# A change to a kernel

A Trainium2 kernel in raw Bass. Each change is traced through the code before it is run; then its result is given, and at the end why.

## The inputs

From the reference program:

~~~python
kernel_name = 'mk_gnn_ffn_d2_gnn_r8_30ad30'
~~~

The reference program's inputs, by name, type and shape:

~~~text
x: float32 [6250, 256]
src: int32 [100000]
dst: int32 [100000]
L0_gnn_W: float32 [256, 256]
L0_gnn_a_l: float32 [1, 4, 64]
L0_gnn_a_r: float32 [1, 4, 64]
L0_ffn_Wr: float32 [256, 8]
L0_ffn_br: float32 [8]
L0_ffn_W1: float32 [8, 256, 512]
L0_ffn_b1: float32 [8, 512]
L0_ffn_W2: float32 [8, 512, 256]
L0_ffn_b2: float32 [8, 256]
L0_ffn_gamma: float32 [256]
L0_ffn_beta: float32 [256]
L1_gnn_W1: float32 [512, 256]
L1_gnn_g1: float32 [512]
L1_gnn_b1: float32 [512]
L1_gnn_W2: float32 [256, 512]
L1_gnn_g2: float32 [256]
L1_gnn_b2: float32 [256]
L1_ffn_gate_w: float32 [256, 8]
L1_ffn_gate_b: float32 [8]
L1_ffn_w1: float32 [8, 256, 1024]
L1_ffn_b1: float32 [8, 1024]
L1_ffn_w2: float32 [8, 1024, 256]
L1_ffn_b2: float32 [8, 256]
~~~

## The kernel

This version passes the check below. Parts that the changes do not touch are left out, as marked.

~~~python
from contextlib import ExitStack
import concourse.bass as bass
from concourse import mybir
ALU = mybir.AluOpType
ACT = mybir.ActivationFunctionType
AX = mybir.AxisListType
F32 = mybir.dt.float32
F16 = mybir.dt.float16
BF16 = mybir.dt.bfloat16
I32 = mybir.dt.int32
P = 128
N = 6250
D = 256
TILES = 49
# ... lines 15 to 19 left out
EP, EC = P, 782
SHORT = E - (EP - 1) * EC
PADDED = EC - SHORT
ET = 880
PAIR_BITS = 8
PAIR = 1 << PAIR_BITS
PAIRS = ET // 2
TD = 832
HALF = ET // 2
QUAD = 4
QUADS = 4
RING = QUADS * QUAD
DONE = 16 * QUAD
# ... lines 33 to 37 left out
FIRST = EC // BATCH - LATER
# ... lines 39 to 43 left out
OCTS = ET // OCT
# ... lines 45 to 48 left out
CODES = 16
KEYS = 12 + CODES
LOCALS = (ET + P - 1) // P
LAST_LOCAL = ET - (LOCALS - 1) * P
# ... lines 53 to 59 left out
assert 0 < SHORT <= EC and (E + TILES * (PAIR - 1)) // PAIR <= PAIRS and ET % RING == 0
# ... lines 61 to 70 left out
def setup(nc, c, ctx):
    sb = lambda name, shape, dt: ctx.enter_context(nc.sbuf_tensor(name, shape, dt))
    c.iota = sb("iota", [P, ET], F32)
    c.iota16 = sb("iota16", [P, ET], F16)
# ... lines 75 to 80 left out
    c.zeros = sb("zeros", [P, EC], F32)
    c.zeros16 = sb("zeros16", [P, HALF], F16)
# ... lines 83 to 85 left out
    with nc.Block() as block:
        @block.gpsimd
        def _(pool):
            nc.gpsimd.iota(c.iota[:, :], [[1, ET]], base=0, channel_multiplier=0,
                           allow_small_or_imprecise_dtypes=True).then_inc(made, 1)
            nc.gpsimd.iota(c.iota16[:, :], [[1, ET]], base=0, channel_multiplier=0,
# ... lines 92 to 99 left out
        def _(dve):
            dve.wait_ge(made, 7)
            dve.tensor_scalar(c.ident[:, :], c.iota[:, 0:P], c.pidx[:, 0:1], None, ALU.is_equal)
            dve.tensor_scalar(c.ident16[:, :], c.iota[:, 0:P], c.pidx[:, 0:1], None, ALU.is_equal)
# ... lines 104 to 125 left out
                body(t - lag, (t - lag) % u, (t - lag) // u)
def stepped(eng, stages, total, u):
    whole = total // u * u
    for t in range(u):
        for lag, body in stages:
            if t >= lag:
                body(t - lag, (t - lag) % u, (t - lag) // u)
    with eng.Fori(1, total // u) as i:
        for k in range(u):
            for lag, body in stages:
                body(i * u + (k - lag), (k - lag) % u, i - 1 if k < lag else i)
    for t in range(whole, total + max(lag for lag, _ in stages)):
        for lag, body in stages:
            if t - lag < total:
                body(t - lag, (t - lag) % u, (t - lag) // u)
def sort_edges(nc, c, x, src, dst):
    c.phase = "sort"
    sem = lambda name: nc_sem(nc, c, name)
    trio = c.trio
    place_ready, onehot, paid, spread, placed, unpacked = (
        sem(s) for s in "place_ready onehot paid spread placed unpacked".split())
    cleared, emptied_table, positioned, copied, passed, padded, beyond = (
# ... lines 148 to 154 stand in the diff
        {t: sem(f"{s}_{t}") for t in ("dst", "src")}
        for s in ("split totalled summed based ended table masked scanned picked usedhit "
                  "pos_whole").split())
    tailed, offset, diagonal, shifted = (
# ... lines 159 to 165 stand in the diff
        sb = lambda name, shape, dt: ctx.enter_context(nc.sbuf_tensor(f"sort_{name}", shape, dt))
        ps = lambda name, shape: ctx.enter_context(nc.psum_tensor(f"sort_{name}", shape, F32))
        keys = {t: sb(f"key_{t}", [EP, EC], I32) for t in ("src", "dst")}
        others = {t: sb(f"oth_{t}", [EP, EC], I32) for t in ("src", "dst")}
        tmp_i = sb("tmp_i", [EP, EC], I32)
        pay1, pay2 = sb("pay1", [EP, EC], F32), sb("pay2", [EP, EC], F32)
        hi16 = {t: sb(f"hi16_{t}", [EP, EC], F16) for t in ("src", "dst")}
        both16 = {t: sb(f"both16_{t}", [EP, EC], F16) for t in ("src", "dst")}
        shift = {t: sb(f"shift_{t}", [EP, EC], I32) for t in ("src", "dst")}
        masks = sb("masks", [EP, 2 * BOTH, EC], F16)
        tail, tail_i = sb("tail", [EP, BOTH], F32), sb("tail_i", [EP, BOTH, 2], I32)
        off_i, off_parts = sb("off_i", [EP, 2, 2 * BOTH], I32), sb("off_parts", [EP, 2 * BOTH, 2], F32)
        diag = sb("diag", [EP, 4, 2, EP], F16)
# ... lines 179 to 185 stand in the diff
        nt, inc = (sb(n, [P, TILES], F32) for n in ("nt", "inc"))
        off = sb("off", [P, 2 * BOTH], F32)
        col_i, col_f, endc = sb("col_i", [TILES, 2], I32), sb("col_f", [TILES, 1], F32), sb("endc", [TILES, 1], F32)
# ... lines 189 to 195 stand in the diff
        codes = room[:, 0:ET * CODES].bitcast(BF16).rearrange("p (t f) -> p t f", f=CODES)
# ... lines 197 to 202 stand in the diff
        ps_pos = ps("pos", [P, 2, 512])
        block = ctx.enter_context(nc.Block())
        halves = lambda t: t.rearrange("p (a b) -> p a b", a=2)
        @block.sync
        def _(sp):
            sp.wait_ge(padded, 4)
            for t, (key, other) in (("dst", (dst, src)), ("src", (src, dst))):
                for to, of in ((keys[t], key), (others[t], other)):
                    sp.dma_start(to[0:EP - 1, :], of[0:(EP - 1) * EC].rearrange("(p c) -> p c", p=EP - 1)
                                 ).then_inc(loaded[t], 16)
                    sp.dma_start(to[EP - 1:EP, 0:SHORT], of[(EP - 1) * EC:E].rearrange("(p c) -> p c", p=1)
                                 ).then_inc(loaded[t], 16)
            sp.dma_start(c.x0[0:N, :], x[:, :]).then_inc(filled, 16)
            sp.dma_start(c.x0[N:NP, :], c.zeros[0:PADS, 0:D]).then_inc(filled, 16)
            sp.dma_start(c.slots_in[0:X1 * SLOTS, :].rearrange("(p r) d -> p r d", p=P),
                         c.zeros[:, 0:D].unsqueeze(1).broadcast_to([P, X1 * SLOTS // P, D])).then_inc(filled, 16)
            sp.wait_ge(cleared, 1)
            sp.dma_start(c.slots_dst[0:P * TD, :].rearrange("(p t) w -> p t w", p=P), back[:, :, :]
                         ).then_inc(emptied_table, 16)
            sp.wait_ge(evicted, 1)
            sp.dma_start(c.codes[:, :], codes[:, :, :].rearrange("p t f -> p (t f)")).then_inc(local_stored, 16)
            sp.wait_ge(evicted, 4)
            sp.dma_start(c.locals[0:(LOCALS - 1) * P, :].rearrange("(k t) p -> t k p", t=P),
                         local[:, 0:(LOCALS - 1) * P].rearrange("t (k p) -> t k p", p=P)).then_inc(local_stored, 16)
            sp.dma_start(c.locals[(LOCALS - 1) * P:ET, :], local[0:LAST_LOCAL, (LOCALS - 1) * P:LOCALS * P]
                         ).then_inc(local_stored, 16)
            sp.wait_ge(local_stored, 48)
            sp.wait_ge(filled, 48)
        @block.gpsimd
        def _(pool):
            for t in ("dst", "src"):
                pool.memset(keys[t][:, SHORT:EC], NP + P).then_inc(padded, 1)
                pool.memset(others[t][:, SHORT:EC], 0).then_inc(padded, 1)
# ... lines 236 to 253 left out
                    batch(i, s)
            for s in range(FIRST % 4):
                pool.wait_ge(sent[s], (FIRST // 4) * (16 * B))
                batch(FIRST // 4, s)
            for s in range(4):
                pool.wait_ge(sent[s], 16 * B * (FIRST // 4 + (s < FIRST % 4)))
        bits = {"dst": 7, "src": PAIR_BITS}
        runs = {"dst": TD, "src": PAIRS}
        ranks = {"dst": ps_pos, "src": accs[0]}
        steps = {"dst": [0], "src": [0]}
        def stepper(t):
            n = steps[t]
            def step(ins):
                ins.then_inc(split[t], 1)
                n[0] += 1
                dve_of[0].wait_ge(split[t], n[0])
            return step
        dve_of = [None]
        def dve_keys(dve, t):
            step = stepper(t)
            key, oth = keys[t], others[t]
            dve.wait_ge(loaded[t], 64)
# ... lines 276 to 289 stand in the diff
                step(dve.tensor_copy(plo[:, :], key[:, :]))
                step(dve.tensor_scalar(tmp_i[:, :], oth[:, :], 7, None, ALU.bitwise_and))
                step(dve.tensor_scalar(oth[:, :], oth[:, :], 3, None, ALU.arith_shift_right))
                step(dve.tensor_copy(pay2[:, :], oth[:, :]))
                step(dve.tensor_scalar(ptile[:, :], plo[:, :], 8.0, 8.0, ALU.mult, ALU.add))
                step(dve.tensor_tensor(pay1[:, :], ptile[:, :], tmp_i[:, :], ALU.add))
        def dve_rank(dve, t, first, last):
            def marks(q):
                if t == "src":
                    dve.wait_ge(shifted["dst"], 4 * q + 12)
                for b, one in ((2 * q, ONE), (2 * q + 1, SECOND)):
                    dve.tensor_scalar(masks[:, bass.ds(b, 1), :].rearrange("p a c -> p (a c)"), hi16[t][:, :],
                                      c.iota[0:EP, bass.ds(b, 1)], float(one), ALU.is_equal, ALU.mult
                                      ).then_inc(masked[t], 1)
            def both(q, k, more):
                dve.wait_ge(masked[t], 2 * q + 2)
                dve.wait_ge(tailed[t], q + 1)
                dve.wait_ge(picked[t], q + 1)
                dve.tensor_tensor_scan(cum[:, k, :], masks[:, bass.ds(2 * q, 1), :].rearrange("p a c -> p (a c)"),
                                       masks[:, bass.ds(2 * q + 1, 1), :].rearrange("p a c -> p (a c)"), 0.0,
                                       ALU.add, ALU.add).then_inc(scanned[t], 1)
                if more:
                    marks(q + 1)
                dve.wait_ge(scanned[t], q + 1)
                dve.tensor_copy(tail[:, bass.ds(q, 1)], cum[:, k, EC - 1:EC]).then_inc(tailed[t], 1)
                dve.wait_ge(usedhit[t], q + 1)
                dve.scalar_tensor_tensor(out=hit[:, k, :], in0=both16[t][:, :], scalar=c.iota[0:EP, bass.ds(q, 1)],
                                         in1=cum[:, k, :], op0=ALU.is_equal, op1=ALU.mult).then_inc(picked[t], 1)
# ... lines 318 to 326 left out
        def dve_offsets(dve, t, bucket_of):
            step = stepper(t)
            whole, many = float(1 << bits[t]), runs[t]
# ... lines 330 to 356 left out
            dve.tensor_scalar(ge[:, 0:many], c.iota[0:TILES, 0:many], endc[:, 0:1], None, ALU.is_ge).then_inc(based[t], 1)
            dve.wait_ge(table[t], 1)
            if t == "dst":
                step(dve.tensor_copy(bucket_of[0:1, :].rearrange("p (a b) -> p a b", a=2), accs[0][0:1, :, 0:many // 2]))
# ... lines 361 to 364 left out
        def dve_positions(dve, t):
            step = stepper(t)
            key, oth = keys[t], others[t]
            dve.wait_ge(pos_whole[t], 1)
            step(dve.tensor_copy(halves(tmp_i[:, :]), ranks[t][0:EP, :, 0:HC]))
            step(dve.tensor_scalar(key[:, :], tmp_i[:, :], 2, 1023, ALU.arith_shift_right, ALU.bitwise_and))
            step(dve.tensor_scalar(tmp_i[:, :], tmp_i[:, :], 12, None, ALU.arith_shift_right))
            step(dve.tensor_tensor(tmp_i[:, :], tmp_i[:, :], key[:, :], ALU.subtract))
            step(dve.tensor_tensor(tmp_i[:, :], tmp_i[:, :], shift[t][:, :], ALU.mult))
            step(dve.tensor_tensor(key[:, :], key[:, :], tmp_i[:, :], ALU.add))
            dve.wait_ge(shifted[t], 2 * TILES + 10)
            step(dve.tensor_tensor(halves(tmp_i[:, :]), halves(key[:, :]), accs[1][0:EP, :, 0:HC], ALU.add))
            step(dve.tensor_scalar(key[:, :], tmp_i[:, :], 127, None, ALU.bitwise_and))
            lo, at = (plo, ptile) if t == "src" else (turn_lo, turn_at)
            step(dve.tensor_copy(lo[:, :], key[:, :]))
            step(dve.tensor_scalar(key[:, :], tmp_i[:, :], 7, None, ALU.arith_shift_right))
            step(dve.tensor_copy(at[:, :], key[:, :]))
# ... lines 382 to 385 left out
        @block.vector
        def _(dve):
            dve.memset(out_of[:, :], 0.0).then_inc(beyond, 1)
            dve.tensor_scalar(edge[:, :], c.pidx[:, :], float(EP - 1), None, ALU.is_equal).then_inc(beyond, 1)
            dve.wait_ge(beyond, 2)
            dve.tensor_scalar(out_of[:, HC - PADDED:HC], c.iota[:, 0:PADDED], float(P), float(ET * P + P - 1), ALU.mult,
                              ALU.add).then_inc(beyond, 1)
            dve.wait_ge(beyond, 3)
            dve.tensor_scalar(out_of[:, :], out_of[:, :], edge[:, 0:1], None, ALU.mult).then_inc(beyond, 1)
            dve_of[0] = dve
            dve.memset(off[:, :], 0.0).then_inc(beyond, 1)
            dve.wait_ge(beyond, 5)
            dve_keys(dve, "dst")
            dve_rank(dve, "dst", 0, BOTH - 1)
            dve_offsets(dve, "dst", c.buc_d)
            dve_keys(dve, "src")
            dve_rank(dve, "src", 0, MIDDLE)
            dve_positions(dve, "dst")
            dve_rank(dve, "src", MIDDLE, BOTH - 1)
            dve_offsets(dve, "src", c.buc_s)
            dve_positions(dve, "src")
            def factors(t, k, turn):
# ... lines 408 to 417 stand in the diff
                ins.then_inc(unpacked, 1)
                n[0] += 1
                dve.wait_ge(unpacked, n[0])
            dve.wait_ge(placed, 1)
            step(dve.tensor_copy(halves(u1[:, :]), accs[0][:, :, 0:HALF]))
            step(dve.tensor_scalar(u2[:, :], u1[:, :], 3, None, ALU.arith_shift_right))
            step(dve.tensor_scalar(c.loc_s[:, :], u2[:, :], -1.0, None, ALU.add))
            step(dve.tensor_scalar(u2[:, :], u1[:, :], 7, None, ALU.bitwise_and))
            step(dve.tensor_scalar(halves(u3[:, :]), accs[1][:, :, 0:HALF], -8.0, float(ZROW), ALU.mult, ALU.add))
            step(dve.tensor_tensor(c.idx_s[:, 0:ET], u3[:, :], u2[:, :], ALU.subtract))
            step(dve.tensor_copy(c.deg[:, :], psd[:, 0:TILES]))
            dve.sem_inc(local_ready, 1)
            fields = ((0, 4, 5, 3), (4, 4, 3, 3), (8, 8, 0, 7))
            step(dve.tensor_scalar(u2[:, :], u1[:, :], 3, None, ALU.arith_shift_right))
            step(dve.tensor_scalar(u2[:, :], u2[:, :], -1.0, None, ALU.add))
            for at, many, shift, low in fields:
                step(dve.tensor_scalar(u3[:, :], u2[:, :], shift, low, ALU.arith_shift_right, ALU.bitwise_and))
                step(dve.tensor_copy(field[:, :], u3[:, :]))
                step(dve.tensor_tensor(codes[:, :, at:at + many], field[:, :].unsqueeze(2).broadcast_to([P, ET, many]),
                                       c.iota[:, 0:many].unsqueeze(1).broadcast_to([P, ET, many]), ALU.is_equal))
            dve.sem_inc(evicted, 1)
            dve.wait_ge(turned, 1)
# ... lines 440 to 444 left out
            step(dve.tensor_scalar(c.idx_s[:, ET:ET + RING], u2[:, 0:RING], 0.0, None, ALU.mult))
        @block.scalar
        def _(act):
# ... lines 448 to 459 left out
            def pay(t, k, turn):
                act.wait_ge(place_ready, t + 1)
                act.wait_ge(spread, t + 1)
# ... lines 463 to 465 left out
            stepped(act, [(0, pay)], EC, U)
# ... lines 467 to 517 left out
        def _(pe):
# ... lines 519 to 532 left out
                for q in range(2):
                    for k in range(4):
                        add_offset(pe, "dst", 8 * i + 4 * q + k, k)
                    add_rank(pe, "src", 2 * i + q, q)
            add_offset(pe, "dst", TILES - 1, 0)
            whole_offsets(pe, "dst")
            with pe.Fori(TILES // 8, BOTH // 2) as i:
                add_rank(pe, "src", 2 * i, 0)
                add_rank(pe, "src", 2 * i + 1, 1)
            add_rank(pe, "src", BOTH - 1, 0)
            whole_ranks(pe, "src")
            totals(pe, "src")
            empty_offsets(pe, "src")
            with pe.Fori(0, TILES // 4) as i:
                for k in range(4):
                    add_offset(pe, "src", 4 * i + k, k)
            add_offset(pe, "src", TILES - 1, 0)
            whole_offsets(pe, "src")
            pe.sem_inc(spread, U)
            pe.wait_ge(onehot, 1)
            for acc in accs:
                for a in range(2):
# ... lines 555 to 560 stand in the diff
                    for a in range(2):
                        pe.matmul(acc[:, a, 0:HALF], l12[:, k, m, :], hot[:, k, a * HALF:(a + 1) * HALF],
                                  start=False, stop=False)
                pe.matmul(psd[:, 0:TILES], dlo[:, k, :], dhi[:, k, :], start=False, stop=False
                          ).then_inc(spread, 1)
            stepped(pe, [(0, place)], EC, U)
            for acc in accs:
                for a in range(2):
                    pe.matmul(acc[:, a, 0:HALF], c.zeros16[:, 0:P], c.zeros16[:, :], start=False, stop=True)
            pe.matmul(psd[:, 0:TILES], c.zeros16[:, 0:P], c.zeros16[:, 0:TILES], start=False,
                      stop=True).then_inc(placed, 1)
            pe.wait_ge(local_ready, 1)
            for k in range(LOCALS):
                n = min(P, ET - k * P)
                at = (k % 4) * P
                last = pe.transpose(ps_pos[0:n, k // 4, at:at + P], c.loc_s[:, k * P:k * P + n], c.ident[:, :])
            last.then_inc(turned, 1)
def normalise(dve, sem, rooted, g, x, out, st, mean, rstd, var, done=0):
    tmp = var
    n = [0]
    def step(ins):
        ins.then_inc(sem, 1)
        n[0] += 1
        dve.wait_ge(sem, done + n[0])
# ... lines 585 to 602 left out
def root(pool, c, sem, rooted, passed, g, rstd, var, done=0):
# ... lines 604 to 609 left out
def attention_tables(dve, c, wide, col, whole, five, tabled):
    n = [0]
    def step(ins):
        ins.then_inc(tabled, 1)
        n[0] += 1
        dve.wait_ge(tabled, n[0])
# ... lines 616 to 619 left out
    step(dve.tensor_tensor(c.other[:, :, 1:5, :], five[:, :, 1:5].unsqueeze(3).broadcast_to([P, OCTS, 4, 5]),
                           five[:, :, :].unsqueeze(2).broadcast_to([P, OCTS, 4, 5]), ALU.not_equal))
# ... lines 622 to 624 left out
    step(dve.tensor_scalar(c.owner[:, :, 1:5], five[0:TILES, :, 1:5], c.pidx[0:TILES, 0:1], None, ALU.is_equal))
    step(dve.tensor_copy(c.owner[:, :, 0], c.owner[:, :, 1]))
    step(dve.tensor_copy(whole[:, 0, :], c.iota[:, 0:P]))
    for k, (at, many, shift, low) in enumerate(((12, 4, 5, 3), (16, 4, 3, 3), (20, 8, 0, 7))):
        step(dve.tensor_scalar(whole[:, 1, :], whole[:, 0, :], shift, low, ALU.arith_shift_right, ALU.bitwise_and))
        step(dve.tensor_copy(wide[:, k, :], whole[:, 1, :]))
        step(dve.tensor_scalar(col[:, 0:1], c.pidx[:, :], -float(at), None, ALU.add))
        step(dve.tensor_scalar(col[:, 1:2], col[:, 0:1], 0.0, FAR, ALU.is_ge, ALU.mult))
        step(dve.tensor_scalar(col[:, 2:3], col[:, 0:1], float(many), None, ALU.is_lt))
        step(dve.tensor_tensor(col[:, 1:2], col[:, 1:2], col[:, 2:3], ALU.mult))
        step(dve.tensor_scalar(wide[:, k, :], wide[:, k, :], col[:, 0:1], col[:, 1:2], ALU.not_equal, ALU.mult))
    step(dve.tensor_tensor(wide[:, 3, :], wide[:, 0, :], wide[:, 1, :], ALU.add))
    step(dve.tensor_tensor(wide[:, 4, :], wide[:, 3, :], wide[:, 2, :], ALU.add))
# ... lines 638 to 641 left out
    for h in range(HEADS):
        step(dve.tensor_scalar(col[:, 5:6], col[:, 3:4], float(h), None, ALU.is_equal))
        step(dve.tensor_tensor(col[:, 6:7], col[:, 5:6], col[:, 4:5], ALU.mult))
        step(dve.tensor_scalar(c.sel[:, h, :], wide[:, 4, :], col[:, 6:7], None, ALU.add))
def project_heads(nc, c, W, a_l, a_r):
    c.phase = "heads"
    sem = lambda name: nc_sem(nc, c, name)
    wloaded, rooted, lnstep, normed, turned, xt_made, projected, evac, passed, pieced, cut, tabled = (
        sem(s) for s in "wloaded rooted lnstep normed turned xt_made projected evac passed pieced cut tabled".split())
    xin, stored = [sem("xin0"), sem("xin1")], [sem("stored0"), sem("stored1")]
    with ExitStack() as ctx:
        sb = lambda name, shape, dt: ctx.enter_context(nc.sbuf_tensor(f"heads_{name}", shape, dt))
# ... lines 654 to 662 left out
        wide, col = sb("wide", [P, 5, P], F32), sb("col", [P, 16], F32)
# ... lines 664 to 667 left out
        def _(sp):
            sp.dma_start(w[:, :, 0:D], W.rearrange("(k p) d -> p k d", p=P)).then_inc(wloaded, 16)
            for j, a in enumerate((a_l, a_r)):
                sp.dma_start(al[:, j, :], a.rearrange("a h d -> a (h d)").broadcast_to([P, D])).then_inc(wloaded, 16)
# ... lines 672 to 679 left out
        def _(dve):
            n = [0]
            def step(ins):
                ins.then_inc(lnstep, 1)
                n[0] += 1
                dve.wait_ge(lnstep, n[0])
            dve.sem_inc(normed, 2)
            attention_tables(dve, c, wide, col, whole, five, tabled)
# ... lines 688 to 695 left out
            def pieces(g, s):
# ... lines 697 to 699 left out
                if isinstance(g, int) and g == GROUPS - 1:
                    last = own[:, UNROLL - 1, :]
                    dve.tensor_scalar(bad[:, 0, :], c.valid[:, 0:1].broadcast_to([P, HEADS]), -FAR, FAR, ALU.mult, ALU.add
# ... lines 703 to 777 left out
def gather_rows(pool, few, table, ring, gathered, freed, copied, passed, total=ET):
    with pool.Fori(0, total // RING) as i:
        for h in range(QUADS):
            pool.wait_ge(copied, QUADS * i + h + 1)
            pool.wait_ge(freed, (QUADS * i + h) * QUAD + QUAD)
            pool.sem_inc(passed, 1)
            for k in range(QUAD):
                pool.indirect_dma_start(out=ring[:, QUAD * h + k, :], out_offset=None, in_=table[:, :],
                                        in_offset=bass.IndirectOffsetOnAxis(ap=few[:, h, k:k + 1], axis=0)
                                        ).then_inc(gathered[h], 16)
def first_indices(nc, idx, few, copied):
    for k in range(QUADS):
        nc.scalar.copy(few[:, k, :], idx[:, QUAD * k:QUAD * k + QUAD]).then_inc(copied, 1)
def next_indices(nc, act, idx, few, gathered, copied, q, k, turn_):
    act.wait_ge(gathered[k], DONE * turn_ + DONE)
    nc.scalar.copy(few[:, k, :], idx[:, bass.ds(q * QUAD + RING, QUAD)]).then_inc(copied, 1)
def one_hots(dve, c, local, oh, q, k, compare):
    return dve.tensor_tensor(oh[:, QUAD * k:QUAD * k + QUAD, :], c.iota[:, 0:P].unsqueeze(1).broadcast_to([P, QUAD, P]),
                             local[:, bass.ds(q * QUAD, QUAD)].unsqueeze(2).broadcast_to([P, QUAD, P]), compare)
def attend(nc, c):
    c.phase = "attend"
    W = HD + 1
    sem = lambda name: nc_sem(nc, c, name)
    (copied, passed, turned, evicted, spread, reduced, chain, chained, scaled, located, looked, scoring, scored,
     exped, weighed, oh_made, scattered, added, fallen, rescaled, tables, tabled) = (
        sem(s) for s in ("copied passed turned evicted spread reduced chain chained scaled located looked "
# ... lines 804 to 808 left out
    with ExitStack() as ctx:
        sb = lambda name, shape, dt: ctx.enter_context(nc.sbuf_tensor(f"attend_{name}", shape, dt))
# ... lines 811 to 813 left out
        line = sb("line", [P, 2, OCT * P], F16)
# ... lines 815 to 826 left out
        ps_key = ps("key", [P, OCT * P], BF16)
# ... lines 828 to 832 left out
        def _(sp):
            sp.sem_inc(located, 2)
            def codes(o, k, turn):
                sp.wait_ge(turned, o + 1)
                with nc.allow_non_contiguous_dma("sixteen numbers beside each row"):
                    sp.dma_start(row[:, slots(k), TW:RW].bitcast(BF16),
                                 c.codes[:, bass.ds(o * (OCT * CODES), OCT * CODES)].rearrange("p (t f) -> p t f", f=CODES)
                                 ).then_inc(coded[k], 16)
            def lines(o, k, turn):
                sp.wait_ge(located, o + 1)
                sp.dma_start(line[:, k % 2, :], c.locals[bass.ds(o * OCT, OCT), :].rearrange("(a t) p -> a (t p)", a=1)
                             .broadcast_to([P, OCT * P])).then_inc(lined[k % 2], 16)
            stepped(sp, [(0, codes), (1, lines)], OCTS, ROWS)
        @block.gpsimd
        def _(pool):
            pool.memset(keys[:, :, :], 0.0).then_inc(emptied, 1)
            def fetch(o, k, turn):
                pool.wait_ge(copied, o + 1)
                for h in range(2):
                    pool.wait_ge(weighed, o * OCT + QUAD * h + QUAD)
                    pool.sem_inc(passed, 1)
                    for m in range(QUAD * h, QUAD * h + QUAD):
# ... lines 855 to 859 left out
        def _(pe):
            pe.sem_inc(spread, 2 * ODD)
# ... lines 862 to 876 left out
            def turn_keys(o, k, turn):
                pe.wait_ge(coded[k], 16 * turn + 16)
                pe.wait_ge(evicted, o + 1)
                for h in range(2):
                    pe.wait_ge(gathered[2 * k + h], DONE * turn + DONE)
                    for m in range(QUAD * h, QUAD * h + QUAD):
# ... lines 883 to 885 left out
            def spread_pair(o, k, j):
# ... lines 887 to 891 left out
                last.then_inc(spread, 1)
            def spread_first(o, k, turn):
                pe.wait_ge(evicted, o + 2)
                spread_pair(o, k, 0)
            def look(o, k, turn):
# ... lines 897 to 911 left out
            def scatter_first(o, k, turn):
                pe.wait_ge(oh_made, o + 1)
                scatter_pair(o, k, 0)
            pair = lambda body, j: lambda o, k, turn: body(o, k, j)
# ... lines 916 to 919 left out
        def _(act):
# ... lines 921 to 926 left out
            def evict(o, k, turn):
                act.wait_ge(turned, o + 1 + ROWS)
                act.wait_ge(spread, o * ODD + ODD)
                nc.scalar.copy(keys[0:KEYS, k % 2, :], ps_key[0:KEYS, :]).then_inc(evicted, 1)
                if not isinstance(o, int) or o + ROWS < OCTS:
                    nc.scalar.copy(few[:, k, :], c.idx_s[:, bass.ds((o + ROWS) * OCT, OCT)]
                                   ).then_inc(copied, 1)
            def exponentials(o, k, turn):
# ... lines 935 to 938 left out
            def weigh(lo, hi):
                def body(o, k, turn):
# ... lines 941 to 947 left out
            def falls(o, k, turn):
# ... lines 949 to 952 left out
        def _(dve):
# ... lines 954 to 968 left out
            def reduce_pair(o, k, j):
                dve.wait_ge(spread, o * ODD + j + 2 * ODD + 1)
# ... lines 971 to 973 left out
            def follow(o, k, turn):
                dve.wait_ge(reduced, o * ODD + ODD + 2)
                dve.tensor_tensor(cand[:, :, :, :], pmax[:, k % 2].unsqueeze(2).broadcast_to([P, HEADS, 5, 5]),
                                  c.other[:, bass.ds(o, 1), :, :].broadcast_to([P, HEADS, 5, 5]), ALU.add
# ... lines 978 to 992 left out
            def locate(o, k, turn):
                dve.wait_ge(lined[k % 2], 32 * turn + 16 * (k // 2) + 16)
                dve.wait_ge(looked, o + 1)
                dve.tensor_scalar(oht[:, k % 2, :], line[:, k % 2, :], c.pidx[:, 0:1], None, ALU.is_equal
                                  ).then_inc(located, 1)
            def hots(o, k, turn):
                dve.wait_ge(scattered, o * ODD + ODD)
                dve.tensor_tensor(oh[:, OCT * (k % 2):OCT * (k % 2) + OCT, :],
                                  c.iota[:, 0:P].unsqueeze(1).broadcast_to([P, OCT, P]),
                                  c.loc_s[:, bass.ds(o * OCT, OCT)].unsqueeze(2).broadcast_to([P, OCT, P]), ALU.is_equal
                                  ).then_inc(oh_made, 1)
            def score(o, k, turn):
# ... lines 1005 to 1018 left out
            def find_first(o, k, turn):
                find(o, 0)
            def find_rest(o, k, turn):
                for j in range(1, ODD):
                    find(o, j)
            def rescale(o, k, turn):
# ... lines 1025 to 1027 left out
                dve.tensor_tensor(at, at, fall[:, k, 1, :].unsqueeze(2).broadcast_to([P, HEADS, W]), ALU.mult
# ... lines 1029 to 1036 left out
            pair = lambda body, j: lambda o, k, turn: body(o, k, j)
# ... lines 1038 to 1042 left out
def close_attention(nc, c):
    c.phase = "close"
    W = D + 4
    sem = lambda name: nc_sem(nc, c, name)
    rooted, lnstep, summed, normed, used, passed, counted, allsummed = (
        sem(s) for s in "rooted lnstep summed normed used passed counted allsummed".split())
    xin, stored = [sem("xin0"), sem("xin1")], [sem("stored0"), sem("stored1")]
    with ExitStack() as ctx:
        sb = lambda name, shape, dt: ctx.enter_context(nc.sbuf_tensor(f"close_{name}", shape, dt))
# ... lines 1052 to 1066 left out
        def _(dve):
            dve.sem_inc(summed, 2)
            def body(g, s, j):
# ... lines 1070 to 1075 left out
                dve.tensor_tensor(att, att, den[:, :, :].unsqueeze(3).broadcast_to([P, UNROLL, HEADS, HD]), ALU.mult
# ... lines 1077 to 1117 left out
def choose_experts(nc, c, Wr, br):
    c.phase = "choose"
    sem = lambda name: nc_sem(nc, c, name)
    loaded, step, given, expd = (sem(s) for s in "loaded step given expd".split())
    with ExitStack() as ctx:
        sb = lambda name, shape, dt: ctx.enter_context(nc.sbuf_tensor(f"choose_{name}", shape, dt))
# ... lines 1124 to 1130 left out
        def _(sp):
            sp.dma_start(wr[:, :, :], Wr.rearrange("(k p) e -> p k e", p=P)).then_inc(loaded, 16)
            sp.dma_start(brow[:, :], br.rearrange("(a e) -> a e", a=1).broadcast_to([P, X0])).then_inc(loaded, 16)
# ... lines 1134 to 1149 left out
        def _(dve):
# ... lines 1151 to 1173 left out
            for m in range(2):
# ... lines 1175 to 1178 left out
                do(dve.tensor_scalar(eq[:, :], c.iota[:, 0:X0], one[:, 4 + m:5 + m], 4.0, ALU.is_equal, ALU.mult))
# ... lines 1180 to 1187 left out
def experts0(nc, c, W1, b1, W2, b2, gamma, beta):
# ... lines 1189 to 1191 left out
    sem = lambda name: nc_sem(nc, c, name)
    (wloaded, wready, rooted, lnstep, turned, xt_made, hidden, gelued, mixed, emptied, passed, step, out, copied) = (
        sem(s) for s in ("wloaded wready rooted lnstep turned xt_made hidden gelued mixed emptied passed step "
                         "out copied").split())
    xin, stored = [sem("xin0"), sem("xin1")], [sem("stored0"), sem("stored1")]
    sent = [sem(f"sent{k}") for k in range(2)]
    with ExitStack() as ctx:
        sb = lambda name, shape, dt: ctx.enter_context(nc.sbuf_tensor(f"experts0_{name}", shape, dt))
# ... lines 1200 to 1215 left out
        def _(sp):
            for m in range(2):
# ... lines 1218 to 1220 left out
                with nc.allow_non_contiguous_dma("a bias, one element to a partition"):
                    sp.dma_start(b1s[:, m, :], b1[bass.ds(e, 1)].rearrange("a (k p) -> p (a k)", p=P)
                                 ).then_inc(wloaded, 16)
                sp.dma_start(b2s[:, m, :], b2[bass.ds(e, 1)].broadcast_to([P, D])).then_inc(wloaded, 16)
            for t, d in ((gam, gamma), (bet, beta)):
                sp.dma_start(t[:, :], d.rearrange("(a e) -> a e", a=1).broadcast_to([P, D])).then_inc(wloaded, 16)
# ... lines 1227 to 1311 left out
        def _(dve):
# ... lines 1313 to 1326 left out
            bias = b2s[:, 0:1, :].broadcast_to([P, UNROLL, D])
            wide = lambda t: t[:, :].unsqueeze(1).broadcast_to([P, UNROLL, D])
            def body(g, s, j):
# ... lines 1330 to 1340 left out
                dve.tensor_tensor(yo[:, s], yo[:, s], wide(gam), ALU.mult).then_inc(step, 1)
                dve.wait_ge(step, at + UNROLL + 2)
                dve.tensor_tensor(yo[:, s], yo[:, s], wide(bet), ALU.add).then_inc(step, 1)
# ... lines 1344 to 1348 left out
def prepare_conv(nc, c):
    c.phase = "prep"
    sem = lambda name: nc_sem(nc, c, name)
    rooted, lnstep, normed, passed, step, powd, returned, unpacked = (
        sem(s) for s in "rooted lnstep normed passed step powd returned unpacked".split())
    xin, stored = [sem("xin0"), sem("xin1")], [sem("stored0"), sem("stored1")]
    with ExitStack() as ctx:
        sb = lambda name, shape, dt: ctx.enter_context(nc.sbuf_tensor(f"prep_{name}", shape, dt))
# ... lines 1357 to 1385 left out
        def _(dve):
# ... lines 1387 to 1393 left out
            def body(g, s, j):
# ... lines 1395 to 1397 left out
                dis = c.dis[:, bass.ds(g * UNROLL, UNROLL)].unsqueeze(2).broadcast_to([P, UNROLL, D])
# ... lines 1399 to 1411 left out
def aggregate(nc, c, tag, table):
    c.phase = tag
    sem = lambda name: nc_sem(nc, c, name)
    copied, passed, oh_made, scattered, added = (sem(s) for s in "copied passed oh_made scattered added".split())
    gathered = [sem(f"gathered{k}") for k in range(QUADS)]
    with ExitStack() as ctx:
        few = ctx.enter_context(nc.sbuf_tensor(f"{tag}_few", [P, QUADS, QUAD], I32))
        sent = ctx.enter_context(nc.sbuf_tensor(f"{tag}_sent", [P, RING, D], F32))
        oh = ctx.enter_context(nc.sbuf_tensor(f"{tag}_oh", [P, RING, P], F32))
        ps_sum = ctx.enter_context(nc.psum_tensor(f"{tag}_sum", [P, 2 * QUAD, 512], F32))
# ... lines 1422 to 1426 left out
        def _(act):
            first_indices(nc, c.idx_d, few, copied)
            indices = lambda q, k, turn_: next_indices(nc, act, c.idx_d, few, gathered, copied, q, k, turn_)
            skewed(act, [(0, indices)], TD // QUAD, QUADS)
        @block.tensor
        def _(pe):
            pe.sem_inc(scattered, RING)
            def scatter(q, k, turn_):
                pe.wait_ge(oh_made, q + 1)
                pe.wait_ge(gathered[k], DONE * turn_ + DONE)
                for m in range(QUAD):
                    pe.wait_ge(added, q * QUAD + m + 1)
                    pe.matmul(ps_sum[:, QUAD * (k % 2) + m, 0:D], oh[:, QUAD * k + m, :], sent[:, QUAD * k + m, :],
                              start=True, stop=True).then_inc(scattered, 1)
            skewed(pe, [(0, scatter)], TD // QUAD, QUADS)
        @block.vector
        def _(dve):
            dve.sem_inc(added, 8)
            def hots(q, k, turn_):
                dve.wait_ge(scattered, q * QUAD + QUAD)
                one_hots(dve, c, c.loc_d, oh, q, k, ALU.is_equal).then_inc(oh_made, 1)
            def add(q, k, turn_):
                for m in range(QUAD):
                    tile = q * QUAD + m
# ... lines 1451 to 1454 left out
                    dve.tensor_tensor(here, here, ps_sum[:, QUAD * (k % 2) + m, 0:D], ALU.add).then_inc(added, 1)
            skewed(dve, [(0, hots), (1, add)], TD // QUAD, QUADS)
            dve.wait_ge(added, TD + 8)
def conv_hidden(nc, c, W1t, g1, b1, W2t):
# ... lines 1459 to 1463 left out
    sem = lambda name: nc_sem(nc, c, name)
    (wloaded, scaled, turned, xt_made, hidden, statted, kept, passed, step, rooted, relued, sent, emptied, out) = (
        sem(s) for s in ("wloaded scaled turned xt_made hidden statted kept passed step rooted relued sent emptied "
                         "out").split())
    stored = [sem("stored0"), sem("stored1")]
    with ExitStack() as ctx:
        sb = lambda name, shape, dt: ctx.enter_context(nc.sbuf_tensor(f"conv_{name}", shape, dt))
# ... lines 1471 to 1481 left out
        with nc.Block() as block:
            @block.sync
            def _(sp):
                sp.dma_start(w1[:, :, :], W1t.rearrange("(k p) f -> p k f", p=P)).then_inc(wloaded, 16)
                sp.dma_start(w2[:, :, :], W2t.rearrange("(k p) f -> p k f", p=P)).then_inc(wloaded, 16)
                with nc.allow_non_contiguous_dma("norm weights, one element to a partition"):
# ... lines 1488 to 1491 left out
            def _(dve):
                dve.sem_inc(turned, 14)
                def body(g, s, j):
                    acc = c.acc[:, bass.ds(g * (UNROLL * D), UNROLL * D)].rearrange("p (k d) -> p k d", d=D)
                    dis = c.dis[:, bass.ds(g * UNROLL, UNROLL)].unsqueeze(2).broadcast_to([P, UNROLL, D])
                    dve.wait_ge(turned, g * UNROLL + 14)
                    dve.tensor_tensor(ag[:, :, :], acc, dis, ALU.mult).then_inc(scaled, 1)
                    for m in range(2 * FC):
                        f, half = m // 2, m % 2
                        n = LAST if isinstance(g, int) and half else NH
# ... lines 1502 to 1615 left out
def close_conv(nc, c, g2, b2, gate_w, gate_b):
    c.phase = "closeconv"
    sem = lambda name: nc_sem(nc, c, name)
# ... lines 1619 to 1622 left out
    with ExitStack() as ctx:
        sb = lambda name, shape, dt: ctx.enter_context(nc.sbuf_tensor(f"closeconv_{name}", shape, dt))
# ... lines 1625 to 1631 left out
        with nc.Block() as block:
            @block.sync
            def _(sp):
                for t, d in ((gam, g2), (bet, b2), (gb, gate_b)):
                    sp.dma_start(t[:, :], d.rearrange("(a e) -> a e", a=1).broadcast_to([P, d.shape[0]])
# ... lines 1637 to 1640 left out
            def _(pe):
# ... lines 1642 to 1652 left out
                def add_squares(g, s, j):
                    pe.wait_ge(squared, g + 1)
                    for k in range(UNROLL):
                        real = vones if isinstance(g, int) and k == UNROLL - 1 else c.ones
# ... lines 1657 to 1667 left out
            def _(dve):
# ... lines 1669 to 1675 left out
                def scale(g, s, j):
                    dis = c.dis[:, bass.ds(g * UNROLL, UNROLL)].unsqueeze(2).broadcast_to([P, UNROLL, D])
# ... lines 1678 to 1682 left out
                wide = mean[:, :].unsqueeze(1).broadcast_to([P, UNROLL, D])
                def square(g, s, j):
                    dve.wait_ge(used, g + 1)
                    dve.tensor_tensor(view(g), view(g), wide, ALU.subtract).then_inc(done2, 1)
# ... lines 1687 to 1693 left out
                twice = c.ident[:, :].unsqueeze(1).broadcast_to([P, 2, P])
# ... lines 1695 to 1697 left out
                dve.tensor_tensor(halved(rstd), vcol[:, 2:4].unsqueeze(2).broadcast_to([P, 2, P]), twice, ALU.mult
# ... lines 1699 to 1720 left out
        def _(dve):
            dve.sem_inc(normed, 2)
            view = lambda g: c.acc[:, bass.ds(g * (UNROLL * D), UNROLL * D)].rearrange("p (k d) -> p k d", d=D)
            wide = lambda t: t[:, :].unsqueeze(1).broadcast_to([P, UNROLL, D])
            def body(g, s, j):
# ... lines 1726 to 1732 left out
                do(dve.tensor_tensor(x3[:, s], view(g), wide(gam), ALU.mult), 1)
                do(dve.tensor_tensor(x3[:, s], x3[:, s], wide(bet), ALU.add), 2)
# ... lines 1735 to 1741 left out
                dve.tensor_tensor(c.logit[:, bass.ds(g * (UNROLL * X1), UNROLL * X1)].rearrange("p (k e) -> p k e", e=X1),
                                  psg[:, s, 0:UNROLL * X1].rearrange("p (k e) -> p k e", e=X1),
                                  gb[:, :].unsqueeze(1).broadcast_to([P, UNROLL, X1]), ALU.add).then_inc(taken, 1)
# ... lines 1745 to 1783 left out
def route(nc, c):
    c.phase = "route"
    sem = lambda name: nc_sem(nc, c, name)
    step, given, peed = (sem(s) for s in "step given peed".split())
    T8 = TILES * X1
    with ExitStack() as ctx:
        sb = lambda name, shape, dt: ctx.enter_context(nc.sbuf_tensor(f"route_{name}", shape, dt))
        p, e, oh, inc, tot, before, tmp = (sb(n, [P, T8], F32) for n in "p e oh inc tot before tmp".split())
        mx, sm, pm, idx, pos, kept, to, node = (sb(n, [P, TILES], F32) for n in "mx sm pm idx pos kept to node".split())
# ... lines 1793 to 1796 left out
        w8 = lambda t: t[:, :].unsqueeze(2).broadcast_to([P, TILES, X1])
# ... lines 1798 to 1811 left out
        def _(dve):
# ... lines 1813 to 1826 left out
            eight = c.iota[:, 0:X1].unsqueeze(1).broadcast_to([P, TILES, X1])
# ... lines 1828 to 1830 left out
            do(dve.tensor_tensor(te(oh), w8(idx), eight, ALU.is_equal))
# ... lines 1832 to 1852 left out
            do(dve.tensor_tensor(to[:, :], pos[:, :], node[:, :], ALU.subtract))
            do(dve.tensor_tensor(to[:, :], to[:, :], kept[:, :], ALU.mult))
            do(dve.tensor_tensor(c.put[:, :], to[:, :], node[:, :], ALU.add))
def dispatch(nc, c):
    c.phase = "dispatch"
    sem = lambda name: nc_sem(nc, c, name)
    copied, passed, free = (sem(s) for s in "copied passed free".split())
    xin, sent = [sem("xin0"), sem("xin1")], [sem("sent0"), sem("sent1")]
    with ExitStack() as ctx:
        sb = lambda name, shape, dt: ctx.enter_context(nc.sbuf_tensor(f"dispatch_{name}", shape, dt))
# ... lines 1863 to 1872 left out
        def _(pool):
            pool.sem_inc(free, 2)
            def send(g, s, turn, before):
                pool.wait_ge(xin[s], 16 * turn + 16)
# ... lines 1877 to 1893 left out
def experts1(nc, c, w1, b1, w2, b2):
# ... lines 1895 to 1898 left out
    sem = lambda name: nc_sem(nc, c, name)
    (turned, xt_made, hidden, relued, mixed, emptied, wfree, yfree, passed) = (
        sem(s) for s in "turned xt_made hidden relued mixed emptied wfree yfree passed".split())
    loaded, stored = [sem("loaded0"), sem("loaded1")], [sem("stored0"), sem("stored1")]
    with ExitStack() as ctx:
        sb = lambda name, shape, dt: ctx.enter_context(nc.sbuf_tensor(f"experts1_{name}", shape, dt))
# ... lines 1905 to 1918 left out
        def _(sp):
            def load(e, s, j):
# ... lines 1921 to 1926 left out
                with nc.allow_non_contiguous_dma("a bias, one element to a partition"):
                    sp.dma_start(b1s[:, s, :], b1[one].rearrange("a (k p) -> p (a k)", p=P)).then_inc(loaded[s], 16)
                sp.dma_start(b2s[:, s, :], b2[one].broadcast_to([P, D])).then_inc(loaded[s], 16)
# ... lines 1930 to 2005 left out
def combine(nc, c, out):
    c.phase = "combine"
    BIG = 3.4028234663852886e38
    sem = lambda name: nc_sem(nc, c, name)
    copied, passed, summed, step, gated = (sem(s) for s in "copied passed summed step gated".split())
    xin, got, stored = ([sem(f"{n}0"), sem(f"{n}1")] for n in ("xin", "got", "stored"))
    with ExitStack() as ctx:
        sb = lambda name, shape, dt: ctx.enter_context(nc.sbuf_tensor(f"combine_{name}", shape, dt))
# ... lines 2014 to 2063 left out
        def _(act):
# ... lines 2065 to 2073 left out
            def store(g, s):
                act.wait_ge(summed, g + 3)
                if isinstance(g, int):
# ... lines 2077 to 2093 left out
def build(nc, a, out):
    c = Ctx()
    with ExitStack() as ctx:
# ... lines 2097 to 2099 left out
        sb = lambda name, shape, dt: ctx.enter_context(nc.sbuf_tensor(name, shape, dt))
        c.x0, c.x1, c.xn1, c.x2, c.xn2, c.x3, c.xn3, c.t_x = (
            dram(name, [NP, D]) for name in ("x0", "x1", "xn1", "x2", "xn2", "x3", "xn3", "t_x"))
        c.t_h, c.locals = dram("t_h", [NP, TW]), dram("locals", [ET, P], F16)
        c.codes = dram("codes", [P, ET * CODES], BF16)
        c.slots_in = dram("slots_in", [X1 * SLOTS + NP, D])
        c.slots_dst = dram("slots_dst", [P * TD + P + ET - TD, 2], I32)
# ... lines 2107 to 2113 left out
        with ExitStack() as early:
            c.trio = early.enter_context(nc.sbuf_tensor("trio", [EP, 3, EC], I32))
            with ExitStack() as att:
                sa = lambda name, shape, dt: att.enter_context(nc.sbuf_tensor(name, shape, dt))
                c.idx_s, c.loc_s, c.buc_s = sa("idx_s", [P, ET + RING], I32), sa("loc_s", [P, ET], F32), sa("buc_s", [1, PAIRS], I32)
# ... lines 2119 to 2170 left out
~~~

## The check

Each version is built for the chip and then run in the instruction-level simulator with its race detector on. The run must end, and the outputs must be finite and agree with the reference within bounds. A version can fail by a data race, a semaphore race, a deadlock, NaN or inf, wrong values, a read of memory that it has not written, or a refusal by the build. The simulator fills memory that was never written with NaN and refuses most reads of bytes that still belong to an earlier tile.

## Change 1, to the kernel above

~~~diff
--- before.py
+++ after.py
@@ -148,7 +148,7 @@
         sem(s) for s in "cleared emptied_table positioned copied passed padded beyond".split())
     local_ready, turned, evicted, local_stored = (
         sem(s) for s in "local_ready turned evicted local_stored".split())
-    filled = sem("filled")
+    filled, degreed = sem("filled"), sem("degreed")
     sent = [sem(f"sent{s}") for s in range(4)]
     loaded = {"dst": sem("loaded_dst"), "src": sem("loaded_src")}
     split, totalled, summed, based, ended, table, masked, scanned, picked, usedhit, pos_whole = (
@@ -159,7 +159,7 @@
         {t: sem(f"{s}_{t}") for t in ("dst", "src")}
         for s in "tailed offset diagonal shifted".split())
     given = sem("given")
-    U = 4
+    U = 8
     B = BATCH
     HC = EC // 2
     with ExitStack() as ctx:
@@ -179,7 +179,7 @@
         cum, hit = sb("cum", [EP, 2, EC], F32), sb("hit", [EP, 2, EC], F32)
         plo, ptile = sb("plo", [EP, EC], F32), sb("ptile", [EP, EC], F32)
         turn_lo, turn_at = sb("turn_lo", [EP, EC], F32), sb("turn_at", [EP, EC], F32)
-        dst_lo, dst_hi = sb("dst_lo", [EP, EC], F32), sb("dst_hi", [EP, EC], F32)
+        dst_lo, dst_hi = sb("dst_lo", [EP, EC + QUAD], F16), sb("dst_hi", [EP, EC + QUAD], F16)
         tot = sb("tot", [EP, BOTH, 2], F32)
         out_of, edge = sb("out_of", [EP, HC], F32), sb("edge", [EP, 1], F32)
         small_i = sb("small_i", [P, 2, TILES], I32)
@@ -189,7 +189,6 @@
         ge = sb("ge", [TILES, TD], F32)
         lo1 = sb("lo1", [EP, U, P], F16)
         l12 = sb("l12", [EP, U, 2, P], F16)
-        hot = sb("hot", [EP, U, ET], F16)
         dlo, dhi = sb("dlo", [EP, U, P], F16), sb("dhi", [EP, U, TILES], F16)
         few = sb("few", [EP, 4, B, 3], I32)
         room = masks[:, :, :].rearrange("p b c -> p (b c)")
@@ -197,6 +196,7 @@
         u1, u2, u3, field = (room[:, ET * (CODES + 2 * k):ET * (CODES + 2 * k + 2)].bitcast(dt)
                              for k, dt in enumerate((I32, I32, I32, F32)))
         local = room[:, ET * (CODES + 8):ET * (CODES + 8) + LOCALS * P]
+        hot = room[:, ET * (CODES + 10):ET * (CODES + 10 + U)].rearrange("p (u t) -> p u t", u=U)
         back = sb("back", [P, TD, 2], I32)
         accs = [ps("acc1", [P, 2, 512]), ps("acc2", [P, 2, 512])]
         psd, pss = ps("psd", [P, 512]), ps("pss", [P, 512])
@@ -276,14 +276,14 @@
             step(dve.tensor_scalar(tmp_i[:, :], key[:, :], 7, None, ALU.arith_shift_right))
             step(dve.tensor_copy(hi16[t][:, :], tmp_i[:, :]))
             if t == "dst":
-                step(dve.tensor_copy(dst_hi[:, :], tmp_i[:, :]))
+                step(dve.tensor_copy(dst_hi[:, 0:EC], tmp_i[:, :]))
             step(dve.tensor_scalar(shift[t][:, :], tmp_i[:, :], 1, None, ALU.bitwise_and))
             step(dve.tensor_scalar(tmp_i[:, :], key[:, :], 8, None, ALU.arith_shift_right))
             step(dve.tensor_copy(both16[t][:, :], tmp_i[:, :]))
             step(dve.tensor_scalar(key[:, :], key[:, :], 127, None, ALU.bitwise_and))
             step(dve.tensor_scalar(oth[:, :], oth[:, :], -1.0, float(ZROW), ALU.mult, ALU.add))
             if t == "dst":
-                step(dve.tensor_copy(dst_lo[:, :], key[:, :]))
+                step(dve.tensor_copy(dst_lo[:, 0:EC], key[:, :]))
                 step(dve.tensor_copy(trio[:, 1, :], oth[:, :]))
                 dve.tensor_scalar(trio[:, 2, :], key[:, :], 1.0, None, ALU.add).then_inc(positioned, 1)
             else:
@@ -408,10 +408,16 @@
                 dve.wait_ge(spread, t + 1)
                 dve.tensor_scalar(lo1[:, k, :], c.iota16[0:EP, 0:P], plo[:, bass.ds(t, 1)], None, ALU.is_equal
                                   ).then_inc(place_ready, 1)
-                dve.tensor_scalar(hot[:, k, :], c.iota16[0:EP, :], ptile[:, bass.ds(t, 1)], None, ALU.is_equal)
-                dve.tensor_scalar(dlo[:, k, :], c.iota16[0:EP, 0:P], dst_lo[:, bass.ds(t, 1)], None, ALU.is_equal)
-                dve.tensor_scalar(dhi[:, k, :], c.iota16[0:EP, 0:TILES], dst_hi[:, bass.ds(t, 1)], None,
-                                  ALU.is_equal).then_inc(onehot, 1)
+                if k % QUAD == 0:
+                    dve.wait_ge(spread, t + QUAD)
+                    many = QUAD if k or not isinstance(t, int) else min(QUAD, EC - t)
+                    for to, of, wide in ((dlo, dst_lo, P), (dhi, dst_hi, TILES)):
+                        dve.tensor_tensor(to[:, k:k + many, :],
+                                          c.iota16[0:EP, 0:wide].unsqueeze(1).broadcast_to([EP, many, wide]),
+                                          of[:, bass.ds(t, many)].unsqueeze(2).broadcast_to([EP, many, wide]),
+                                          ALU.is_equal).then_inc(degreed, 1)
+                dve.tensor_scalar(hot[:, k, :], c.iota16[0:EP, :], ptile[:, bass.ds(t, 1)], None, ALU.is_equal
+                                  ).then_inc(onehot, 1)
             stepped(dve, [(0, factors)], EC, U)
             n = [0]
             def step(ins):
@@ -555,6 +561,8 @@
                     pe.matmul(acc[:, a, 0:HALF], c.zeros16[:, 0:P], c.zeros16[:, :], start=True, stop=False)
             pe.matmul(psd[:, 0:TILES], c.zeros16[:, 0:P], c.zeros16[:, 0:TILES], start=True, stop=False)
             def place(t, k, turn):
+                if k % QUAD == 0:
+                    pe.wait_ge(degreed, (2 * U // QUAD) * turn + 2 * (k // QUAD) + 2)
                 pe.wait_ge(onehot, t + 1)
                 pe.wait_ge(paid, t + 1)
                 for m, acc in enumerate(accs):
~~~

### Trace

1. The diff, in order.
- New semaphore `degreed`.
- `U` goes from 4 to 8. It sizes `lo1`, `l12`, `dlo`, `dhi`, `hot` and the credit `pe.sem_inc(spread, U)`.
- `dst_lo` and `dst_hi` become F16, with width `EC + QUAD` = 786.
- `hot` loses its own tensor and becomes a view of `room`, that is, of `masks`.
- In `dve_keys`, the copies write `dst_hi[:, 0:EC]` and `dst_lo[:, 0:EC]`.
- In `factors`, `dlo` and `dhi` are made four slots at a time, each instruction adding 1 to `degreed`. `onehot` now rides on the `hot` write.
- In `place`, PE waits on `degreed` when `k % QUAD == 0`.

2. Space per partition. `dst_lo` and `dst_hi` shrink from 2·782·4 = 6256 bytes to 2·786·2 = 3144. The old `hot` gave back 4·880·2 = 7040 bytes. The growth is `lo1` 1024, `l12` 2048, `dlo` 1024 and `dhi` 4·49·2 = 392. The net is a decrease, so space is not at issue.

3. Does the `hot` view overlap another view of `room`? `codes` covers columns 0 to 16·880 = 14080. The four `u` views cover 14080 to 21120. `local` runs from 24·880 = 21120 to 21120 + 7·128 = 22016. `hot` runs from 26·880 = 22880 to 34·880 = 29920, disjoint from all of them. Keys reach NP+P = 6400, and 6400>>8 = 25, so `masks` needs about 2·25 or more rows of 782, or 39100 columns. The value of `BOTH` is left out, but that range contains the view.

4. Could `hot` overwrite mask rows still being read? 22880/782 is row 29 and 29920/782 is row 38, so PE's offset reads for "src" matter. DVE runs `dve_positions(dve, "src")` before `factors`, and that holds `dve.wait_ge(shifted[t], 2 * TILES + 10)`. On PE, `whole_offsets(pe, "src")` follows the last `add_offset`. The Trainium skill's TensorE page says matmuls start and complete in program order, so a completion there covers the offset matmuls. The incrementing line is left out. DVE's own scans of the masks are covered by `dve.wait_ge(scanned[t], q + 1)`. Nothing printed leaves this open.

5. Slot reuse with U = 8. PE gives 8 credits, then one per `place`. At t = 8, slot 0, DVE waits `spread` >= 9 before `lo1`, which means place 0 is done. The group then waits `t + QUAD` = 12, meaning places 0 to 3 are done, exactly the old readers of slots 0 to 3. At t = 12, k = 4, the wait is 16, covering places 4 to 7. At t = 776 it is 780, covering places 768 to 771. At t = 780 it is 784, covering places up to 775. Reuse of `dlo`, `dhi` and `hot` is ordered.

6. Can the larger wait deadlock? At t = 8 DVE needs place 3, which needs `onehot` >= 4, `paid` >= 4 and `degreed` >= 2. DVE supplied its factors at t = 0 to 3. ACT's `pay` for those trips needs `place_ready` up to 4, raised by then. At t = 780 place 775 is needed, and all its factors are issued. No cycle forms.

7. `degreed` counts. Each trip of eight adds 2 at k = 0 and 2 at k = 4, so 4. PE's wait is 4·turn + 2·(k//4) + 2. Turn 0 gives 2 and 4. Turn 50 gives 202 and 204. In the tail, turn = 97, k = 0 gives 390, and DVE has added 97·4 + 2 = 390. k = 4 gives 392, reached at t = 780. At k = 1 to 3, PE has already passed the group's wait. All increments come from DVE. The counts agree.

8. Moving `onehot`: does anything lose its signal? `place` reads `l12` (behind `paid`), `hot` (behind `onehot`), and `dlo`, `dhi` (behind `degreed`). `lo1` goes to ACT behind `place_ready`. Each reader keeps a signal from its writer.

9. Operand and value checks. The copies convert int32 to F16, as the `hi16` copy does. Values reach 127 for `dst_lo` and 50 for `dst_hi`, exact in F16. The comparison has output shape [EP, many, wide], and both inputs broadcast to that shape in SBUF. Both inputs start at partition 0, so the two-input quadrant rule of the Trainium skill's VectorE page is met.

10. Which columns does the group instruction read? The line is `of[:, bass.ds(t, many)]` with `many = QUAD if k or not isinstance(t, int) else min(QUAD, EC - t)`. First trips: t = 0, k = 0 gives min(4, 782) = 4, columns 0 to 3. t = 4, k = 4 gives columns 4 to 7. In the Fori, i = 50, k = 4 gives columns 404 to 407, and the last trip i = 96 gives 768 to 771 and 772 to 775.

11. The tail of `stepped`: `whole` = 782 // 8 · 8 = 776, so t = 776 to 781 as Python integers with k = 0 to 5. At t = 776, k = 0, `many` = min(4, 6) = 4, columns 776 to 779. At t = 780, k = 4 is truthy, so the `min` is skipped and `many` = 4. The columns read are 780 to 783. The allocation of 786 keeps that in bounds.

12. Who writes columns 782 and 783? The printed writers are `dst_hi[:, 0:EC]` and `dst_lo[:, 0:EC]`, ending at column 781. In the passing version both tensors were exactly `EC` wide, and unchanged lines had no such columns to fill by number. No memset of the pad appears. So both instructions at t = 780 read two F16 columns per partition that nothing has written.

13. Does the result reach PE? The values from columns 782 and 783 go to slots 6 and 7, while PE's tail uses k = 4 and 5 for t = 780 and 781. A comparison with NaN also yields a finite mark. So no wrong sum or NaN output follows. The read itself still takes place, and the check counts a read of unwritten memory as a failure.

14. Weighing. The slot credits, `degreed` counts and operand forms close on printed lines, the `hot` aliasing only in part. The read of columns 782 to 783 of `dst_lo`, then of `dst_hi`, occurs on every schedule, at t = 780. The forecast is a read of never-written memory. The remaining doubt is that the bytes are harmless and might go unnoticed.

Verdict before the run: it reads memory that it has not written, or goes out of bounds (chance of passing: 22 in 100).

### Result

The version read memory that it had not written, or went out of bounds.

~~~text
RuntimeError: Attempt to read data for sbuf tensor sort_dst_lo (id: 58) accessed memory that's partially uninitialized
~~~

## Trying a fix

Steps 11 to 13 found this: `sort_dst_lo` in the message is `dst_lo`, partially uninitialized because columns 782 and 783 are read at t = 780. Capping `many` for every integer t covers `dst_hi` too; a padding memset would only fill unused columns.

~~~diff
--- before.py
+++ after.py
@@ -411,5 +411,5 @@
                 if k % QUAD == 0:
                     dve.wait_ge(spread, t + QUAD)
-                    many = QUAD if k or not isinstance(t, int) else min(QUAD, EC - t)
+                    many = min(QUAD, EC - t) if isinstance(t, int) else QUAD
                     for to, of, wide in ((dlo, dst_lo, P), (dhi, dst_hi, TILES)):
                         dve.tensor_tensor(to[:, k:k + many, :],
~~~

At t = 780 the cap gives 2, so both tensors are read up to column 781 and slots 4 and 5 are written, exactly those PE uses. At t = 0, 4 and 776 it stays 4, as inside the Fori. Each group still adds 2 to `degreed`, so the last wait for 392 is met, and no space is added. The remaining risk is a fault behind the first one, in the `hot` view or the left-out lines. Chance of passing: 90 in 100.

The patched version passed the check.

The pass confirms that reads of `dst_lo` and `dst_hi` now stay within written columns; the patched version was not run on a chip. The patch cures the fault: the reads of unwritten columns are gone. It adds no order and gives up no part of the change. Columns 782 to 785 of both tensors are now unused, so `EC + QUAD` could shrink to `EC`. Zeroing those columns once in `dve_keys` was another place to mend.

## Why change 1 failed

The rule is the stated check: a read of memory that the version has not written can fail it, whether or not the value is used. Before the change, `dst_lo` and `dst_hi` were `EC` wide and each trip read one column, `bass.ds(t, 1)`, so no read passed the last written column. By the code, only the checker objects: PE's last trips skip the two extra slots, so on a chip (not run) no sum would take them.

The trace in hindsight. The forecast was right. Steps 10 to 12 decided it, and they hold. Step 4 rested partly on the left-out increment of `shifted`, and step 3 on an unprinted `BOTH`. Step 13's remark that a NaN comparison gives "a finite mark" is a guess, though nothing depends on it, since slots 6 and 7 go unread. The result settles the doubt in step 14: the harmless bytes were noticed. The patched version's pass supports the closings on slot credits, `degreed` counts and the `hot` view, in the simulator only.

To carry over. When a per-column loop is batched into groups, work out the last partial group by hand for each slot at which it can start, and compare the columns read with those written; padding the allocation keeps the read in bounds but writes nothing.
